# A change to a kernel

A Trainium2 kernel in raw Bass. Each change is traced through the code before it is run; then its result is given, and at the end why.

## The inputs

From the reference program:

~~~python
kernel_name = 'mk_conv_seq_d2_conv_nchw512_r2_c64233'
~~~

The reference program's inputs, by name, type and shape:

~~~text
x: float32 [8, 256, 48, 48]
L0_conv_Wk: float32 [256, 256]
L0_conv_bk: float32 [256]
L0_conv_Wq: float32 [256, 256]
L0_conv_bq: float32 [256]
L0_conv_Wv: float32 [256, 256]
L0_conv_bv: float32 [256]
L0_conv_Wp: float32 [256, 256]
L0_conv_bp: float32 [256]
L1_conv_w_qkv: float32 [768, 256]
L1_conv_w_dw: float32 [768, 1, 5, 5]
L1_conv_w_pw: float32 [96, 8, 8]
L1_conv_w_proj: float32 [256, 512]
L1_conv_bn_gamma: float32 [256]
L1_conv_bn_beta: float32 [256]
~~~

## The kernel

This version passes the check below. Parts that the changes do not touch are left out, as marked.

~~~python
from contextlib import ExitStack
import concourse.bass as bass
from concourse import mybir
from concourse.alu_op_type import AluOpType as ALU
ACT = mybir.ActivationFunctionType
F32 = mybir.dt.float32
F32R = mybir.dt.float32r
AX = mybir.AxisListType
P = 128
NIMG, C, H, W = 8, 256, 48, 48
HW = H * W
CT = C // P
CHUNK = 8 * W
NCH = HW // CHUNK
HEADS0, HD0 = 8, 32
PAIR = 2 * P
NPAIR = HW // PAIR
DIM, SCALE5, PAD = 8, 5, 2
HP, WP = H + 2 * PAD, W + 2 * PAD
NU = 6
PARTS = (1, 2, 1, 2, 0, 0)
HALVES = (0, 0, 1, 1, 0, 1)
EPS_ATT, EPS_BN = 1e-15, 1e-5
DY_PE = 3
NSH = 4
HALF = H // 2
RROWS = HALF + DY_PE - 1
DVE_TAPS = [(dy, dx) for dy in range(SCALE5) for dx in range(SCALE5) if not (dy < DY_PE and dx < NSH)]
NT = len(DVE_TAPS)
DG, AG = 10, HW // (2 * P)
DFIRST = PAD * WP - (DG * 2 * P - H * WP) // 2
assert DFIRST >= 0 and DFIRST + DG * 2 * P <= HP * WP and DFIRST + DG * 2 * P >= (PAD + H) * WP
PRODUCTS = ((0, 0, 0), (0, 1, 0), (2, 0, 1), (2, 1, 1))
SEG = (0, DG, DG + AG, 2 * DG + AG)
NTR = 2 * (DG + AG)
def slot_of(product):
    _, source, half = PRODUCTS[product]
    return 2 * source + half
def wait_count(eng, sem, value):
    if isinstance(value, int) and value <= 0:
        return
    eng.wait_ge(sem, value)
def settle(eng, value):
    return value if isinstance(value, int) else eng.snap(value)
def image_of(array, i):
    return array[i] if isinstance(i, int) else array[bass.ds(i, 1)].rearrange("o p c t -> p (o c) t")
def phase_l0(nc, dram, sem):
    with ExitStack() as ctx:
        def sb(name, shape, dtype=F32):
            return ctx.enter_context(nc.sbuf_tensor(name, shape, dtype))
        def ps(name, shape):
            return ctx.enter_context(nc.psum_tensor(name, shape, F32))
# ... lines 53 to 82 left out
        def ebank(n):
            return ep[:, n % 2, :].rearrange("p (t c) -> p t c", t=2)
# ... lines 85 to 92 left out
        NW = 6
        NE = 2 * NPAIR
        NK = CT * NCH
        PIECES = 4
        PIECE = HW // PIECES
        def piece(array, par, s):
            return array[:, par, :, s * PIECE:(s + 1) * PIECE]
        def split_input(eng, par, it):
            eng.wait_ge(x_in[1 - par], (it + 1 + par) * 16)
            return 1 - par
        block = ctx.enter_context(nc.Block())
        @block.sync
        def _(sp):
            for par in range(2):
                sp.dma_start(xs[:, par], dram["x"][par]).then_inc(x_in[par], 16)
                if par == 0:
                    for dst, name in ((wkqv, "wkqv"), (wp, "wp"), (bqv, "bqv"), (bkp, "bkp"),
                                      (ident, "ident"), (mask32, "mask32")):
                        sp.dma_start(dst[:], dram[name]).then_inc(w_in, 16)
            with sp.Fori(0, NIMG // 2 - 1) as it:
                for par in range(2):
                    written = sp.snap((2 * it + par + 1) * NPAIR)
                    stored = sp.snap((it + 1) * 16)
                    here = sp.snap(2 * it + par)
                    there = sp.snap(2 * it + par + 2)
                    sp.wait_ge(x1_done, written)
                    sp.dma_start(image_of(dram["x1"], here),
                                 xs[:, par]).then_inc(x_out[par], 16)
                    sp.wait_ge(x_out[par], stored)
                    sp.dma_start(xs[:, par], image_of(dram["x"], there)).then_inc(x_in[par], 16)
            for par in range(2):
                n = NIMG - 2 + par
                sp.wait_ge(x1_done, (n + 1) * NPAIR)
                sp.dma_start(dram["x1"][n], xs[:, par]).then_inc(x_out[par], 16)
            for par in range(2):
                sp.wait_ge(x_out[par], 16 * NIMG // 2)
# ... lines 129 to 133 left out
            def product3(out, left, right, start, stop):
                (lhi, llo), (rhi, rlo) = left, right
                nc.tensor.matmul(out, lhi, rhi, start=start, stop=False, skip_group_check=True)
                nc.tensor.matmul(out, lhi, rlo, start=False, stop=False, skip_group_check=True)
                return nc.tensor.matmul(out, llo, rhi, start=False, stop=stop, skip_group_check=True)
            def image(n, par):
                def x_part(kc, first, size):
                    return tuple(x[:, par, kc, first:first + size] for x in (xhi, xlo))
                def w_part(kc, first, size):
                    return tuple(w[:, kc, first:first + size] for w in (whi, wlo))
# ... lines 144 to 240 left out
        def _(act):
            act.wait_ge(w_in, 16 * NW)
            nc.scalar.copy(whi[:], wkqv[:]).then_inc(w_hi, 1)
            def high(par, s):
                nc.scalar.copy(piece(xhi, par, s), piece(xs, par, s)).then_inc(hi_ready, 1)
            act.wait_ge(x_in[0], 16)
            for s in range(PIECES):
                high(0, s)
            def image(n, par, it, nxt):
                def exponentials(g):
                    act.wait_ge(e_filled, n * NE + g + 1)
                    wait_count(act, ctx_step, n * NPAIR + g - 1)
                    nc.scalar.copy(ekT[:, g % 2], ebank(g)).then_inc(e_freed, 1)
                def exp_q(g):
                    act.wait_ge(q_shifted, n * NPAIR + g + 1)
                    nc.scalar.activation(qs[:, g], qs[:, g], ACT.Exp).then_inc(q_exp, 1)
                wait_count(act, e_filled, n * NE)
                for g in range(NK):
                    m, c = g // NCH, g % NCH
                    act.wait_ge(k_filled, n * NK + g + 1)
                    nc.scalar.activation(keys[:, m, c * CHUNK:(c + 1) * CHUNK], kx[:, (g + 1) % 2, :CHUNK],
                                         ACT.Identity, bias=bkp[:, 0, m:m + 1]).then_inc(k_freed, 1)
                wait_count(act, rk_ready, n)
                for m in range(CT):
                    act.wait_ge(nmax_ready, n * CT + m + 1)
                    nc.scalar.activation(keys[:, m, :], keys[:, m, :], ACT.Exp, bias=nmax[:, m:m + 1],
                                         accum_out=ksum[:, m:m + 1]).then_inc(exp_done, 1)
                for g in range(NPAIR):
                    if g >= 2:
                        exponentials(g - 2)
                    exp_q(g)
                    if nxt and 5 <= g < 5 + PIECES:
                        if g == 5:
                            wait_count(act, qv_filled, n * NPAIR)
                        high(split_input(act, par, it), g - 5)
                for g in range(NPAIR - 2, NPAIR):
                    exponentials(g)
                act.wait_ge(m_filled, n + 1)
                act.wait_ge(rk_ready, n + 1)
                wait_count(act, mtlo_ready, n)
                wait_count(act, x_filled, n * NPAIR)
                for h in range(CT):
                    last = nc.scalar.activation(mt[:, h], kx[:, 1, h * C:(h + 1) * C], ACT.Copy, scale=rk[:, h:h + 1])
                last.then_inc(mt_ready, 1)
                act.wait_ge(mt_ready, n + 1)
                nc.scalar.copy(mthi[:], mt[:]).then_inc(mthi_ready, 1)
                for g in range(NPAIR):
                    act.wait_ge(e_filled, n * NE + NPAIR + g + 1)
                    wait_count(act, x_filled, n * NPAIR + (g - 1 if g >= 2 else 0))
                    nc.scalar.copy(qnhi[:, g % 2], ebank(NPAIR + g)).then_inc(e_freed, 1)
            for par in range(2):
                image(par, par, 0, True)
            with act.Fori(1, NIMG // 2 - 1) as it:
                for par in range(2):
                    image(2 * it + par, par, it, True)
            for par in range(2):
                image(NIMG - 2 + par, par, NIMG // 2 - 1, par == 0)
        @block.gpsimd
        def _(pool):
            def image(n):
                for g in range(NPAIR):
                    pool.wait_ge(q_recip, n * NPAIR + g + 1)
                    qh = qs[:, g].rearrange("p t h d -> p (t h) d")
                    nc.gpsimd.tensor_tensor(qh, qh, qrc[:, g % 2].rearrange("p (h o) -> p h o", o=1).to_broadcast(
                        [P, 2 * HEADS0, HD0]), ALU.mult).then_inc(q_ready, 1)
            image(0)
            with pool.Fori(1, NIMG) as n:
                image(n)
        @block.vector
        def _(dve):
# ... lines 311 to 313 left out
            def low(n, par, s):
                dve.wait_ge(hi_ready, n * PIECES + s + 1)
                nc.vector.tensor_tensor(piece(xlo, par, s), piece(xs, par, s), piece(xhi, par, s).bitcast(F32),
                                        ALU.subtract).then_inc(lo_ready, 1)
            for s in range(PIECES):
                low(0, 0, s)
            def image(n, par, nxt):
                def values(g):
                    dve.wait_ge(qv_filled, n * NPAIR + g + 1)
# ... lines 323 to 345 left out
                def low_q(g):
                    dve.wait_ge(e_freed, n * NE + NPAIR + g + 1)
                    wait_count(dve, x_filled, n * NPAIR + (g - 1 if g >= 2 else 0))
                    nc.vector.tensor_tensor(qnlo[:, g % 2], ebank(NPAIR + g), qnhi[:, g % 2].bitcast(F32),
                                            ALU.subtract).then_inc(qnlo_ready, 1)
# ... lines 351 to 359 left out
                for m in range(CT):
                    dve.wait_ge(k_freed, n * NK + (m + 1) * NCH)
                    nc.vector.tensor_reduce(nmax[:, m:m + 1], keys[:, m, :], AX.X, ALU.max,
                                            negate=True).then_inc(nmax_ready, 1)
                for g in range(NPAIR):
                    values(g)
# ... lines 366 to 392 left out
def phase_l1(nc, dram, sem, bnst):
    with ExitStack() as ctx:
        def sb(name, shape, dtype=F32):
            return ctx.enter_context(nc.sbuf_tensor(name, shape, dtype))
        def ps(name, shape):
            return ctx.enter_context(nc.psum_tensor(name, shape, F32))
# ... lines 399 to 430 left out
        (w_in, x_in, zeroed, ones_set, w4_ready, pj_filled, pj_freed, rep_in0, rep_in1, tap_done,
         cv_filled, cv_freed, tr_filled, tr_freed, vk_step, vk_freed,
         vkm_ready, dsel_ready, sa_filled, sa_freed, sb_filled, sb_freed, den_filled, den_freed, r_ready,
         bc_filled, bc_freed, rhi_ready, rlo_ready, spread_ready, y_filled, y_freed, bn_done, y_out) = (
            sem(f"l1_{n}") for n in (
                "w_in x_in zeroed ones_set w4_ready pj_filled pj_freed rep_in0 rep_in1 tap_done "
                "cv_filled cv_freed tr_filled tr_freed vk_step vk_freed "
                "vkm_ready dsel_ready sa_filled sa_freed sb_filled sb_freed den_filled den_freed r_ready "
                "bc_filled bc_freed rhi_ready rlo_ready spread_ready y_filled y_freed bn_done y_out").split())
        rep_in = (rep_in0, rep_in1)
        NW = 10
        NDEN = NCH // 2
        BETWEEN = ((0, 1), (2, 3), (4,), (5,), (6,), (7,), (8, 9))
        def padded(b):
            return qpad[:, b, 0:HP * WP].rearrange("p (r c) -> p r c", r=HP)
        def bc_bank(j):
            return (pj if j < 2 else cv)[:, j % 2]
        def y_bank(k):
            return (tr if k % 4 < 2 else cv)[:, k % 2]
        def unit_at(i, u):
            return (i, u) if u < NU else (i + 1, u - NU)
        block = ctx.enter_context(nc.Block())
        @block.sync
        def _(sp):
            sp.dma_start(x1[:], dram["x1"][0]).then_inc(x_in, 16)
            for dst, name in ((wqkv, "wqkv"), (wproj, "wproj"), (pwbd, "pwbd"), (dws, "dws"), (pw4, "pw4"),
                              (dw4, "dw4"), (ident, "ident"), (mask8, "mask8"), (headsel, "headsel"),
                              (acc[:, 0, 0:8 * P].rearrange("p (c j h) -> p c j h", c=2, j=4), "spread")):
                sp.dma_start(dst if name == "spread" else dst[:], dram[name]).then_inc(w_in, 16)
            def image(i, nxt):
                for u in range(NU):
                    v_proj = settle(sp, i * (NU * NCH) + (u + 1) * NCH)
                    v_half = [settle(sp, (NU * i + u - 1) * NCH + 3 * (h + 1))
                              for h in range(2)]
                    if u == 3:
                        v_y = settle(sp, 2 * NCH * i)
                        at = settle(sp, i - 1)
                        if not isinstance(i, int) or i > 0:
                            sp.wait_ge(y_freed, v_y)
                            store_y(at)
                    if u == NU - 1 and nxt:
                        v_x = settle(sp, i * (NU * NCH) + NU * NCH)
                        at = settle(sp, i + 1)
                        sp.wait_ge(pj_filled, v_x)
                        sp.dma_start(x1[:], image_of(dram["x1"], at)).then_inc(x_in, 16)
                    sp.wait_ge(pj_freed, v_proj)
                    for h in range(2):
                        wait_count(sp, cv_filled, v_half[h])
                        for b in range(4):
                            for s in range(NSH):
                                first = h * HALF * WP + s
                                sp.dma_start(rep[32 * s:32 * s + 32, h, b, :],
                                             qpad[32 * b:32 * b + 32, u % 2, first:first + RROWS * WP]
                                             ).then_inc(rep_in[h], 16)
            def store_y(at):
                sp.dma_start(image_of(dram["y"], at), q[:, 0:2, :]).then_inc(y_out, 16)
            image(0, True)
            with sp.Fori(1, NIMG - 1) as i:
                image(i, True)
            image(NIMG - 1, False)
            sp.wait_ge(y_freed, 2 * NCH * NIMG)
            store_y(NIMG - 1)
            sp.wait_ge(y_out, 16 * NIMG)
        @block.tensor
        def _(pe):
            pe.wait_ge(w_in, 16 * NW)
            pe.wait_ge(w4_ready, 1)
            pe.wait_ge(spread_ready, 1)
            def project(i, u):
                if u == 0:
                    pe.wait_ge(x_in, 16 * i + 16)
                for c in range(NCH):
                    g = i * (NU * NCH) + u * NCH + c
                    wait_count(pe, pj_freed, g - 1)
                    if u == 2 and c == 0:
                        wait_count(pe, bc_freed, 4 * NCH * i)
                    for kc in range(CT):
                        mm = nc.tensor.matmul(pj[:, c % 2, :CHUNK], wqkv[:, kc, u, :],
                                              x1[:, kc, c * CHUNK:(c + 1) * CHUNK],
                                              start=(kc == 0), stop=(kc == CT - 1))
                    mm.then_inc(pj_filled, 1)
            def convolve(i, u):
                for c in range(NCH):
                    half, row = c // (NCH // 2), 8 * (c % (NCH // 2))
                    if c % (NCH // 2) == 0:
                        pe.wait_ge(rep_in[half], (i * NU + u + 1) * (16 * 16))
                    wait_count(pe, cv_freed, i * (NU * NCH) + u * NCH + c - 1)
                    if u == 0 and c == 0:
                        wait_count(pe, bc_freed, 4 * NCH * i)
                    if u == 1 and c == 0:
                        wait_count(pe, y_freed, 2 * NCH * i)
                    if c == 0:
                        pe.wait_ge(tap_done, (i * NU + u + 1) * NT)
                    for b in range(4):
                        taps = rep[:, half, b, :].rearrange("p (r c) -> p r c", c=WP)
                        for dy in range(DY_PE):
                            nc.tensor.matmul(cv[32 * b:32 * b + 32, c % 2, :CHUNK], w4[:, 4 * u + b, dy, :],
                                             taps[:, row + dy:row + dy + 8, 0:W],
                                             start=(dy == 0), stop=False, skip_group_check=True)
                    mm = nc.tensor.matmul(cv[:, c % 2, :CHUNK], pwbd[:, u, :], acc[:, u % 2, c * CHUNK:(c + 1) * CHUNK],
                                          start=False, stop=True, skip_group_check=True)
                    mm.then_inc(cv_filled, 1)
            def product(i, p, groups):
                u, source, half = PRODUCTS[p]
                last = (DG if source == 0 else AG) - 1
                base = i * NTR + SEG[p]
                def step(g):
                    pe.wait_ge(tr_freed, base + g + 1)
                    if g == 0:
                        wait_count(pe, vk_freed, i * 4 + p)
                        pe.wait_ge(ones_set, 1)
                    for t in range(2):
                        mm = nc.tensor.matmul(vk[:, 0:P + 1], kT[:, g % 2, t, :], vT[:, g % 2, t, :],
                                              start=(g == 0 and t == 0), stop=(g == last and t == 1))
                    mm.then_inc(vk_step, 1)
                for g in groups:
                    if g == 0 and source == 0:
                        pe.wait_ge(pj_freed, i * (NU * NCH) + (u + 2) * NCH)
                    if g == 0 and source == 1:
                        pe.wait_ge(cv_freed, i * (NU * NCH) + (u + 2) * NCH)
                    wait_count(pe, tr_freed, base + (g - 1 if g >= 2 else 0))
                    if g == 0 and p:
                        wait_count(pe, y_freed, 2 * NCH * i)
                    for t in range(2):
                        for kv in range(2):
                            if source == 0:
                                first = DFIRST + (2 * g + t) * P
                                src = qpad[:, kv, first:first + P]
                            else:
                                src = kva[:, kv, (2 * g + t) * P:(2 * g + t + 1) * P]
                            mm = nc.tensor.transpose(tr[:, g % 2, (2 * kv + t) * P:(2 * kv + t + 1) * P], src, ident[:])
                    mm.then_inc(tr_filled, 1)
                    if g >= 1:
                        step(g - 1)
                    if g == last:
                        step(g)
            def turn_product(i, p):
                pe.wait_ge(vkm_ready, 4 * i + p + 1)
                wait_count(pe, sb_freed, 4 * i + p)
                nc.tensor.transpose(ao[:, 0:P], vkm[:, p % 2, :], ident[:]).then_inc(sa_filled, 1)
            def project_product(i, p):
                pe.wait_ge(sa_freed, 4 * i + p + 1)
                nc.tensor.matmul(ao[:, P:P + C], vkmT[:, p % 2, :], wproj[:, slot_of(p), :],
                                 start=True, stop=True, skip_group_check=True).then_inc(sb_filled, 1)
            def denominators(i, d):
                if d == 0:
                    pe.wait_ge(sb_freed, 4 * i + 4)
                    pe.wait_ge(dsel_ready, 4 * i + 4)
                    pe.wait_ge(cv_freed, (i + 1) * NU * NCH)
                else:
                    pe.wait_ge(den_freed, i * NDEN + d)
                for j in range(4):
                    for e in range(2):
                        c = 2 * d + e
                        mm = nc.tensor.matmul(ao[32 * j:32 * j + 32, 0:CHUNK], dsel[:, j, e, :],
                                              q[:, j, c * CHUNK:(c + 1) * CHUNK], start=(e == 0), stop=(e == 1),
                                              skip_group_check=True)
                mm.then_inc(den_filled, 1)
            def attend(i, between):
                denominators(i, 0)
                if between:
                    product(i + 1, 0, BETWEEN[0])
                for c in range(NCH):
                    d = c // 2
                    if c % 2 == 0 and d + 1 < NDEN:
                        denominators(i, d + 1)
                    if c % 2 == 0:
                        pe.wait_ge(rhi_ready, i * NDEN + d + 1)
                        pe.wait_ge(rlo_ready, i * NDEN + d + 1)
                    for j in range(4):
                        if c >= 1:
                            pe.wait_ge(bc_freed, 4 * NCH * i + 4 * c + j - 3)
                        elif j == 0 and between:
                            pe.wait_ge(pj_freed, (i + 1) * (NU * NCH) + 2 * NCH)
                        nc.tensor.matmul(bc_bank(j)[:, :CHUNK], spread[:, c % 2, j, :], rhi[:, d % 2, :],
                                         start=True, stop=False)
                        nc.tensor.matmul(bc_bank(j)[:, :CHUNK], spread[:, c % 2, j, :], rlo[:, d % 2, :],
                                         start=False, stop=True).then_inc(bc_filled, 1)
                    if between:
                        product(i + 1, 0, BETWEEN[c + 1])
            def output(i, between):
                pe.wait_ge(bc_freed, 4 * NCH * (i + 1))
                if between:
                    pe.wait_ge(tr_freed, (i + 1) * NTR + DG)
                    pe.wait_ge(cv_freed, (i + 1) * (NU * NCH) + NCH)
                for c in range(NCH):
                    for m in range(CT):
                        k = 2 * c + m
                        if c >= 2:
                            pe.wait_ge(y_freed, 2 * NCH * i + k - 3)
                        for j in range(4):
                            mm = nc.tensor.matmul(y_bank(k)[:, :CHUNK], mt[:, j, m * P:(m + 1) * P],
                                                  q[:, j, c * CHUNK:(c + 1) * CHUNK], start=(j == 0), stop=(j == 3))
                        mm.then_inc(y_filled, 1)
            def image(i, prev, nxt):
                for u in range(NU):
                    if u == 0:
                        if prev:
                            attend(i - 1, True)
                        else:
                            product(i, 0, range(DG))
                    if u == 2:
                        product(i, 2, range(DG))
                    if u == 3:
                        turn_product(i, 2)
                    if u == 2:
                        turn_product(i, 1)
                    convolve(i, u)
                    if u + 2 < NU or nxt:
                        project(*unit_at(i, u + 2))
                    if u == 0 and prev:
                        output(i - 1, True)
                    if u == 0:
                        turn_product(i, 0)
                        project_product(i, 0)
                    if u == 1:
                        product(i, 1, range(AG))
                    if u == 2:
                        project_product(i, 1)
                    if u == 3:
                        project_product(i, 2)
                        product(i, 3, range(AG))
                    if u == 4:
                        turn_product(i, 3)
                    if u == 5:
                        project_product(i, 3)
            project(0, 0)
            project(0, 1)
            image(0, False, True)
            with pe.Fori(1, NIMG - 1) as i:
                image(i, True, True)
            image(NIMG - 1, True, False)
            attend(NIMG - 1, False)
            output(NIMG - 1, False)
        @block.scalar
        def _(act):
            act.wait_ge(w_in, 16 * NW)
            nc.scalar.copy(spread[:], acc[:, 0, 0:8 * P].rearrange("p (c j h) -> p c j h", c=2, j=4)
                           ).then_inc(spread_ready, 1)
            act.wait_ge(zeroed, 1)
            def project(i, u):
                if not (isinstance(i, int) and i == 0 and u < 2):
                    act.wait_ge(tap_done, (i * NU + u - 1) * NT)
                    for h in range(2):
                        act.wait_ge(rep_in[h], (i * NU + u - 1) * 256)
                    if u in (0, 1):
                        act.wait_ge(tr_filled, i * NTR)
                    if u in (2, 3):
                        act.wait_ge(tr_filled, i * NTR + DG)
                    if u in (4, 5):
                        act.wait_ge(tr_filled, i * NTR + SEG[3])
                        if not (isinstance(i, int) and i == 0):
                            act.wait_ge(y_filled, 2 * NCH * i)
                        wait_count(act, bn_done, 2 * NCH * i)
                        wait_count(act, y_out, 16 * i)
                for c in range(NCH):
                    act.wait_ge(pj_filled, i * (NU * NCH) + u * NCH + c + 1)
                    src = pj[:, c % 2, :CHUNK]
                    if PARTS[u] == 0:
                        nc.scalar.activation(q[:, HALVES[u], c * CHUNK:(c + 1) * CHUNK], src, ACT.Relu)
                    dst = padded(u % 2)[:, PAD + 8 * c:PAD + 8 * c + 8, PAD:PAD + W]
                    nc.scalar.copy(dst, src.rearrange("p (r c) -> p r c", c=W)).then_inc(pj_freed, 1)
            def convolve(i, u):
                if u < 4:
                    wait_count(act, tr_filled, i * NTR + (SEG[2] if u >= 2 else 0))
                elif not (isinstance(i, int) and i == 0):
                    act.wait_ge(y_filled, 2 * NCH * i)
                for c in range(NCH):
                    act.wait_ge(cv_filled, i * (NU * NCH) + u * NCH + c + 1)
                    span = slice(c * CHUNK, (c + 1) * CHUNK)
                    if PARTS[u] == 0:
                        dst = q[:, 2 + HALVES[u], span]
                    else:
                        dst = kva[:, PARTS[u] - 1, span]
                    nc.scalar.activation(dst, cv[:, c % 2, :CHUNK], ACT.Copy if PARTS[u] == 2 else ACT.Relu
                                         ).then_inc(cv_freed, 1)
            def product(i, p, groups):
                _, source, _ = PRODUCTS[p]
                last = (DG if source == 0 else AG) - 1
                base = i * NTR + SEG[p]
                for g in groups:
                    act.wait_ge(tr_filled, base + g + 1)
                    wait_count(act, vk_step, base + (g - 1 if g >= 2 else 0))
                    bank = tr[:, g % 2, :].rearrange("p (x t c) -> p x t c", x=2, t=2)
                    nc.scalar.activation(kT[:, g % 2], bank[:, 0], ACT.Relu)
                    nc.scalar.copy(vT[:, g % 2, :, 0:P], bank[:, 1]).then_inc(tr_freed, 1)
                    if g == last:
                        act.wait_ge(vk_step, base + last + 1)
                        wait_count(act, dsel_ready, 4 * i + p - 1)
                        nc.scalar.copy(vkraw[:, p % 2, :], vk[:, 0:P + 1]).then_inc(vk_freed, 1)
            def attend(i, between):
                for d in range(NDEN):
                    if between:
                        product(i + 1, 0, BETWEEN[0] if d == 0 else BETWEEN[2 * d - 1] + BETWEEN[2 * d])
                    act.wait_ge(r_ready, i * NDEN + d + 1)
                    wait_count(act, bc_filled, 4 * NCH * i + (8 if d == 2 else 0))
                    nc.scalar.copy(rhi[:, d % 2, :], rcp[:, d * CHUNK:(d + 1) * CHUNK]).then_inc(rhi_ready, 1)
                if between:
                    product(i + 1, 0, BETWEEN[2 * NDEN - 1] + BETWEEN[2 * NDEN])
            def turn_product(i, p):
                act.wait_ge(sa_filled, 4 * i + p + 1)
                nc.scalar.copy(vkmT[:, p % 2, :], ao[:, 0:P]).then_inc(sa_freed, 1)
            def project_product(i, p):
                act.wait_ge(sb_filled, 4 * i + p + 1)
                if not (isinstance(i, int) and i == 0):
                    act.wait_ge(y_filled, 2 * NCH * i)
                nc.scalar.copy(mt[:, slot_of(p), :], ao[:, P:P + C]).then_inc(sb_freed, 1)
            def output(i):
                for c in range(NCH):
                    for m in range(CT):
                        act.wait_ge(y_filled, 2 * NCH * i + 2 * c + 2)
                        nc.scalar.copy(q[:, m, c * CHUNK:(c + 1) * CHUNK], y_bank(2 * c + m)[:, :CHUNK]
                                       ).then_inc(y_freed, 1)
            def image(i, prev, nxt):
                for u in range(NU):
                    if u == 0:
                        if prev:
                            attend(i - 1, True)
                        else:
                            product(i, 0, range(DG))
                    if u == 2:
                        product(i, 2, range(DG))
                    if u == 3:
                        turn_product(i, 2)
                    if u == 2:
                        turn_product(i, 1)
                    convolve(i, u)
                    if u + 2 < NU or nxt:
                        project(*unit_at(i, u + 2))
                    if u == 0 and prev:
                        output(i - 1)
                    if u == 0:
                        turn_product(i, 0)
                        project_product(i, 0)
                    if u == 1:
                        product(i, 1, range(AG))
                    if u == 2:
                        project_product(i, 1)
                    if u == 3:
                        project_product(i, 2)
                        product(i, 3, range(AG))
                    if u == 4:
                        turn_product(i, 3)
                    if u == 5:
                        project_product(i, 3)
            project(0, 0)
            project(0, 1)
            image(0, False, True)
            with act.Fori(1, NIMG - 1) as i:
                image(i, True, True)
            image(NIMG - 1, True, False)
            attend(NIMG - 1, False)
            output(NIMG - 1)
        @block.gpsimd
        def _(pool):
            nc.gpsimd.memset(qpad[:], 0.0).then_inc(zeroed, 1)
            nc.gpsimd.memset(vT[:, :, :, P:P + 1], 1.0).then_inc(ones_set, 1)
            pool.wait_ge(w_in, 16 * NW)
            def image(i):
                for p in range(4):
                    pool.wait_ge(vk_freed, 4 * i + p + 1)
                    if p >= 2:
                        pool.wait_ge(sa_filled, 4 * i + p - 1)
                    else:
                        wait_count(pool, sa_filled, 4 * i)
                    nc.gpsimd.tensor_tensor(vkm[:, p % 2, :], vkraw[:, p % 2, 0:P], mask8[:], ALU.mult).then_inc(vkm_ready, 1)
                    wait_count(pool, den_filled, NDEN * i)
                    nc.gpsimd.tensor_tensor(dsel[:, slot_of(p)].rearrange("p e h -> p (e h)"),
                                            headsel[:].rearrange("p e h -> p (e h)"),
                                            vkraw[:, p % 2, P:P + 1].to_broadcast([P, 64]), ALU.mult
                                            ).then_inc(dsel_ready, 1)
            def attend(i):
                for d in range(NDEN):
                    pool.wait_ge(rhi_ready, i * NDEN + d + 1)
                    wait_count(pool, bc_filled, 4 * NCH * i + (8 if d == 2 else 0))
                    nc.gpsimd.tensor_tensor(rlo[:, d % 2, :], rcp[:, d * CHUNK:(d + 1) * CHUNK],
                                            rhi[:, d % 2, :].bitcast(F32), ALU.subtract).then_inc(rlo_ready, 1)
            image(0)
            with pool.Fori(1, NIMG) as i:
                attend(i - 1)
                image(i)
            attend(NIMG - 1)
        @block.vector
        def _(dve):
            dve.wait_ge(w_in, 16 * NW)
            dve.wait_ge(spread_ready, 1)
            nc.vector.tensor_tensor(w4[:], pw4[:].rearrange("p b (o c) -> p b o c", o=1).to_broadcast([P, NU * 4, DY_PE, 32]),
                                    dw4[:].rearrange("p b (r o) -> p b r o", o=1).to_broadcast([P, NU * 4, DY_PE, 32]),
                                    ALU.mult).then_inc(w4_ready, 1)
            def taps(i, u):
                dve.wait_ge(pj_freed, i * (NU * NCH) + (u + 1) * NCH)
                wait_count(dve, cv_filled, (i * NU + u - 1) * NCH)
                a = acc[:, u % 2].rearrange("p (r c) -> p r c", c=W)
                for k, (dy, dx) in enumerate(DVE_TAPS):
                    src = padded(u % 2)[:, dy:dy + H, dx:dx + W]
                    w = dws[:, u, SCALE5 * dy + dx:SCALE5 * dy + dx + 1]
                    if k == 0:
                        op = nc.vector.tensor_scalar(a, src, w, None, ALU.mult)
                    else:
                        dve.wait_ge(tap_done, (i * NU + u) * NT + k)
                        op = nc.vector.scalar_tensor_tensor(out=a, in0=src, scalar=w, in1=a, op0=ALU.mult, op1=ALU.add)
                    op.then_inc(tap_done, 1)
            def reciprocals(i, d):
                dve.wait_ge(den_filled, i * NDEN + d + 1)
                r = rcp[:, d * CHUNK:(d + 1) * CHUNK]
                nc.vector.tensor_scalar(r, ao[:, 0:CHUNK], EPS_ATT, None, ALU.add).then_inc(den_freed, 1)
                dve.wait_ge(den_freed, i * NDEN + d + 1)
                nc.vector.reciprocal(r, r).then_inc(r_ready, 1)
            def attend(i):
                reciprocals(i, 0)
                for c in range(NCH):
                    if c % 2 == 0 and c // 2 + 1 < NDEN:
                        reciprocals(i, c // 2 + 1)
                    for j in range(4):
                        k = 4 * c + j
                        dve.wait_ge(bc_filled, 4 * NCH * i + k + 1)
                        qc = q[:, j, c * CHUNK:(c + 1) * CHUNK]
                        nc.vector.tensor_tensor(qc, qc, bc_bank(j)[:, :CHUNK], ALU.mult).then_inc(bc_freed, 1)
            def statistics(i):
                for c in range(NCH):
                    for m in range(CT):
                        dve.wait_ge(y_freed, 2 * NCH * i + 2 * c + m + 1)
                        nc.vector.bn_stats(bnst_at(i, m, c), q[:, m, c * CHUNK:(c + 1) * CHUNK]).then_inc(bn_done, 1)
            def bnst_at(i, m, c):
                if isinstance(i, int):
                    return bnst[:, m, i, c, :]
                return bnst[:, m, bass.ds(i, 1), c, :].rearrange("p o s -> p (o s)")
            def image(i, prev):
                taps(i, 0)
                if prev:
                    attend(i - 1)
                taps(i, 1)
                taps(i, 2)
                if prev:
                    statistics(i - 1)
                for u in range(3, NU):
                    taps(i, u)
            image(0, False)
            with dve.Fori(1, NIMG) as i:
                image(i, True)
            attend(NIMG - 1)
            statistics(NIMG - 1)
def phase_out(nc, dram, sem, bnst):
    with ExitStack() as ctx:
        def sb(name, shape):
            return ctx.enter_context(nc.sbuf_tensor(name, shape, F32))
        RING = 4
# ... lines 878 to 893 left out
        def _(sp):
            sp.dma_start(gb[:], dram["gb"]).then_inc(g_in, 16)
            for n in range(NIMG):
                r = n % RING
                if n >= RING:
                    sp.wait_ge(store[r], 16 * (n // RING))
                sp.dma_start(yb[:, r], dram["y"][n]).then_inc(load[r], 16)
                sp.dma_start(xb[:, r], dram["x1"][n]).then_inc(load[r], 16)
        @block.gpsimd
        def _(pool):
            for n in range(NIMG):
                r = n % RING
                pool.wait_ge(summed, n + 1)
                pool.dma_start(dram["out"][n], yb[:, r]).then_inc(store[r], 16)
            for r in range(RING):
                pool.wait_ge(store[r], 16 * (NIMG // RING))
        @block.scalar
        def _(act):
            act.wait_ge(stat, CT + 1)
            nc.scalar.activation(rt[:], ve[:], ACT.Sqrt).then_inc(root, 1)
            act.wait_ge(stat, CT + 9)
            for n in range(NIMG):
                r = n % RING
                act.wait_ge(load[r], 32 * (n // RING + 1))
                for m in range(CT):
                    last = nc.scalar.activation(yb[:, r, m], yb[:, r, m], ACT.Identity, bias=sh[:, m:m + 1], scale=sc[:, m:m + 1])
                last.then_inc(scaled, 1)
        @block.vector
        def _(dve):
            done = [0]
            def step(op):
                done[0] += 1
                op.then_inc(stat, 1)
                dve.wait_ge(stat, done[0])
            for m in range(CT):
                step(nc.vector.bn_aggr(agg[:, m], bnst[:, m].rearrange("p i c s -> p (i c s)")))
            step(nc.vector.tensor_scalar(ve[:], agg[:, :, 1], EPS_BN, None, ALU.add))
            dve.wait_ge(root, 1)
            dve.wait_ge(g_in, 16)
            step(nc.vector.reciprocal(r0[:], rt[:]))
            step(nc.vector.tensor_tensor(t0[:], r0[:], r0[:], ALU.mult))
            step(nc.vector.tensor_tensor(t0[:], t0[:], ve[:], ALU.mult))
            step(nc.vector.tensor_scalar(t0[:], t0[:], -0.5, 1.5, ALU.mult, ALU.add))
            step(nc.vector.tensor_tensor(r0[:], r0[:], t0[:], ALU.mult))
            step(nc.vector.tensor_tensor(sc[:], r0[:], gb[:, 0], ALU.mult))
            step(nc.vector.tensor_tensor(t0[:], agg[:, :, 0], sc[:], ALU.mult))
            nc.vector.tensor_tensor(sh[:], gb[:, 1], t0[:], ALU.subtract).then_inc(stat, 1)
            for n in range(NIMG):
                r = n % RING
                dve.wait_ge(scaled, n + 1)
                nc.vector.tensor_tensor(yb[:, r], yb[:, r], xb[:, r], ALU.add).then_inc(summed, 1)
def build(nc, dram):
    with ExitStack() as ctx:
        def sem(name):
            return ctx.enter_context(nc.semaphore(name))
        bnst = ctx.enter_context(nc.sbuf_tensor("bnst", [P, CT, NIMG, NCH, 6], F32))
# ... lines 950 to 952 left out
def layouts(inputs):
    import numpy as np
    a = {n: np.ascontiguousarray(v) for n, v in inputs.items()}
    def columns(v, parts):
        return v.reshape(parts, P).T
# ... lines 958 to 975 left out
    out["pw4"] = np.tile(blocks.reshape(NU * 4, 32, 32).transpose(1, 0, 2), (NSH, 1, 1))
# ... lines 977 to 992 left out
def kernel(**inputs):
# ... lines 994 to 997 left out
    arrays, dram = {}, {}
    for name, a in layouts(inputs).items():
        arrays[f"in_{name}"] = a
        dram[name] = nc.dram_tensor(f"in_{name}", a.shape, mybir.dt.from_np(a.dtype), kind="ExternalInput").ap()
    for name in ("x1", "y"):
        dram[name] = nc.dram_tensor(f"scratch_{name}", (NIMG, P, CT, HW), F32).ap()
    dram["out"] = nc.dram_tensor("out_0", (NIMG, P, CT, HW), F32, kind="ExternalOutput").ap()
# ... lines 1005 to 1009 left out
~~~

## The check

Each version is built for the chip and then run in the instruction-level simulator with its race detector on. The run must end, and the outputs must be finite and agree with the reference within bounds. A version can fail by a data race, a semaphore race, a deadlock, NaN or inf, wrong values, a read of memory that it has not written, or a refusal by the build. The simulator fills memory that was never written with NaN and refuses most reads of bytes that still belong to an earlier tile.

## Change 1, to the kernel above

~~~diff
--- before.py
+++ after.py
@@ -440,7 +440,8 @@
         rep_in = (rep_in0, rep_in1)
         NW = 10
         NDEN = NCH // 2
-        BETWEEN = ((0, 1), (2, 3), (4,), (5,), (6,), (7,), (8, 9))
+        Y_CHUNKS = {1: (0, 1, 2), 2: (3, 4, 5)}
+        Y_STORED = 3
         def padded(b):
             return qpad[:, b, 0:HP * WP].rearrange("p (r c) -> p r c", r=HP)
         def bc_bank(j):
@@ -462,7 +463,7 @@
                     v_proj = settle(sp, i * (NU * NCH) + (u + 1) * NCH)
                     v_half = [settle(sp, (NU * i + u - 1) * NCH + 3 * (h + 1))
                               for h in range(2)]
-                    if u == 3:
+                    if u == Y_STORED:
                         v_y = settle(sp, 2 * NCH * i)
                         at = settle(sp, i - 1)
                         if not isinstance(i, int) or i > 0:
@@ -483,7 +484,7 @@
                                              qpad[32 * b:32 * b + 32, u % 2, first:first + RROWS * WP]
                                              ).then_inc(rep_in[h], 16)
             def store_y(at):
-                sp.dma_start(image_of(dram["y"], at), q[:, 0:2, :]).then_inc(y_out, 16)
+                sp.dma_start(image_of(dram["y"], at), q[:, 2:4, :]).then_inc(y_out, 16)
             image(0, True)
             with sp.Fori(1, NIMG - 1) as i:
                 image(i, True)
@@ -517,8 +518,8 @@
                     wait_count(pe, cv_freed, i * (NU * NCH) + u * NCH + c - 1)
                     if u == 0 and c == 0:
                         wait_count(pe, bc_freed, 4 * NCH * i)
-                    if u == 1 and c == 0:
-                        wait_count(pe, y_freed, 2 * NCH * i)
+                    if u in (2, 3) and c == 0:
+                        wait_count(pe, y_freed, 2 * NCH * i - (NCH if u == 2 else 0))
                     if c == 0:
                         pe.wait_ge(tap_done, (i * NU + u + 1) * NT)
                     for b in range(4):
@@ -550,7 +551,7 @@
                         pe.wait_ge(cv_freed, i * (NU * NCH) + (u + 2) * NCH)
                     wait_count(pe, tr_freed, base + (g - 1 if g >= 2 else 0))
                     if g == 0 and p:
-                        wait_count(pe, y_freed, 2 * NCH * i)
+                        wait_count(pe, y_freed, 2 * NCH * i - (NCH if p < 3 else 0))
                     for t in range(2):
                         for kv in range(2):
                             if source == 0:
@@ -587,13 +588,15 @@
                                               skip_group_check=True)
                 mm.then_inc(den_filled, 1)
             def attend(i, between):
+                def group(*gs):
+                    if between:
+                        product(i + 1, 0, gs)
                 denominators(i, 0)
-                if between:
-                    product(i + 1, 0, BETWEEN[0])
+                group(0, 1)
+                denominators(i, 1)
+                group(2, 3)
                 for c in range(NCH):
                     d = c // 2
-                    if c % 2 == 0 and d + 1 < NDEN:
-                        denominators(i, d + 1)
                     if c % 2 == 0:
                         pe.wait_ge(rhi_ready, i * NDEN + d + 1)
                         pe.wait_ge(rlo_ready, i * NDEN + d + 1)
@@ -606,17 +609,18 @@
                                          start=True, stop=False)
                         nc.tensor.matmul(bc_bank(j)[:, :CHUNK], spread[:, c % 2, j, :], rlo[:, d % 2, :],
                                          start=False, stop=True).then_inc(bc_filled, 1)
-                    if between:
-                        product(i + 1, 0, BETWEEN[c + 1])
-            def output(i, between):
+                    if c == 0:
+                        denominators(i, 2)
+                    group(c + 4)
+            def output(i, chunks, u):
                 pe.wait_ge(bc_freed, 4 * NCH * (i + 1))
-                if between:
-                    pe.wait_ge(tr_freed, (i + 1) * NTR + DG)
-                    pe.wait_ge(cv_freed, (i + 1) * (NU * NCH) + NCH)
-                for c in range(NCH):
+                if u is not None:
+                    pe.wait_ge(tr_freed, (i + 1) * NTR + (DG if u == 1 else SEG[3]))
+                    pe.wait_ge(cv_freed, (i + 1) * (NU * NCH) + (u + 1) * NCH)
+                for c in chunks:
                     for m in range(CT):
                         k = 2 * c + m
-                        if c >= 2:
+                        if c >= chunks[0] + 2:
                             pe.wait_ge(y_freed, 2 * NCH * i + k - 3)
                         for j in range(4):
                             mm = nc.tensor.matmul(y_bank(k)[:, :CHUNK], mt[:, j, m * P:(m + 1) * P],
@@ -624,34 +628,36 @@
                         mm.then_inc(y_filled, 1)
             def image(i, prev, nxt):
                 for u in range(NU):
-                    if u == 0:
-                        if prev:
-                            attend(i - 1, True)
-                        else:
-                            product(i, 0, range(DG))
+                    if u == 0 and prev:
+                        attend(i - 1, True)
+                    elif u == 0:
+                        product(i, 0, range(DG))
                     if u == 2:
                         product(i, 2, range(DG))
                     if u == 3:
+                        project_product(i, 1)
+                    if u == 5:
+                        turn_product(i, 3)
+                    convolve(i, u)
+                    if u == 2:
+                        if prev:
+                            output(i - 1, Y_CHUNKS[u], u)
+                        project_product(i, 0)
+                    if u == 3:
                         turn_product(i, 2)
+                    if u + 2 < NU or nxt:
+                        project(*unit_at(i, u + 2))
+                    if u == 1:
+                        if prev:
+                            output(i - 1, Y_CHUNKS[u], u)
+                        turn_product(i, 0)
+                        product(i, 1, range(AG))
                     if u == 2:
                         turn_product(i, 1)
-                    convolve(i, u)
-                    if u + 2 < NU or nxt:
-                        project(*unit_at(i, u + 2))
-                    if u == 0 and prev:
-                        output(i - 1, True)
-                    if u == 0:
-                        turn_product(i, 0)
-                        project_product(i, 0)
-                    if u == 1:
-                        product(i, 1, range(AG))
-                    if u == 2:
-                        project_product(i, 1)
                     if u == 3:
                         project_product(i, 2)
+                    if u == 4:
                         product(i, 3, range(AG))
-                    if u == 4:
-                        turn_product(i, 3)
                     if u == 5:
                         project_product(i, 3)
             project(0, 0)
@@ -661,7 +667,7 @@
                 image(i, True, True)
             image(NIMG - 1, True, False)
             attend(NIMG - 1, False)
-            output(NIMG - 1, False)
+            output(NIMG - 1, range(NCH), None)
         @block.scalar
         def _(act):
             act.wait_ge(w_in, 16 * NW)
@@ -674,15 +680,12 @@
                     for h in range(2):
                         act.wait_ge(rep_in[h], (i * NU + u - 1) * 256)
                     if u in (0, 1):
-                        act.wait_ge(tr_filled, i * NTR)
+                        act.wait_ge(tr_filled, i * NTR - AG)
                     if u in (2, 3):
                         act.wait_ge(tr_filled, i * NTR + DG)
                     if u in (4, 5):
                         act.wait_ge(tr_filled, i * NTR + SEG[3])
-                        if not (isinstance(i, int) and i == 0):
-                            act.wait_ge(y_filled, 2 * NCH * i)
-                        wait_count(act, bn_done, 2 * NCH * i)
-                        wait_count(act, y_out, 16 * i)
+                        wait_count(act, y_filled, 2 * NCH * i)
                 for c in range(NCH):
                     act.wait_ge(pj_filled, i * (NU * NCH) + u * NCH + c + 1)
                     src = pj[:, c % 2, :CHUNK]
@@ -693,8 +696,9 @@
             def convolve(i, u):
                 if u < 4:
                     wait_count(act, tr_filled, i * NTR + (SEG[2] if u >= 2 else 0))
-                elif not (isinstance(i, int) and i == 0):
-                    act.wait_ge(y_filled, 2 * NCH * i)
+                else:
+                    wait_count(act, bn_done, 2 * NCH * i)
+                    wait_count(act, y_out, 16 * i)
                 for c in range(NCH):
                     act.wait_ge(cv_filled, i * (NU * NCH) + u * NCH + c + 1)
                     span = slice(c * CHUNK, (c + 1) * CHUNK)
@@ -719,14 +723,15 @@
                         wait_count(act, dsel_ready, 4 * i + p - 1)
                         nc.scalar.copy(vkraw[:, p % 2, :], vk[:, 0:P + 1]).then_inc(vk_freed, 1)
             def attend(i, between):
+                groups = ((0, 1), (2, 3), (4, 5, 6))
                 for d in range(NDEN):
                     if between:
-                        product(i + 1, 0, BETWEEN[0] if d == 0 else BETWEEN[2 * d - 1] + BETWEEN[2 * d])
+                        product(i + 1, 0, groups[d])
                     act.wait_ge(r_ready, i * NDEN + d + 1)
                     wait_count(act, bc_filled, 4 * NCH * i + (8 if d == 2 else 0))
                     nc.scalar.copy(rhi[:, d % 2, :], rcp[:, d * CHUNK:(d + 1) * CHUNK]).then_inc(rhi_ready, 1)
                 if between:
-                    product(i + 1, 0, BETWEEN[2 * NDEN - 1] + BETWEEN[2 * NDEN])
+                    product(i + 1, 0, range(groups[-1][-1] + 1, DG))
             def turn_product(i, p):
                 act.wait_ge(sa_filled, 4 * i + p + 1)
                 nc.scalar.copy(vkmT[:, p % 2, :], ao[:, 0:P]).then_inc(sa_freed, 1)
@@ -735,42 +740,44 @@
                 if not (isinstance(i, int) and i == 0):
                     act.wait_ge(y_filled, 2 * NCH * i)
                 nc.scalar.copy(mt[:, slot_of(p), :], ao[:, P:P + C]).then_inc(sb_freed, 1)
-            def output(i):
-                for c in range(NCH):
+            def output(i, chunks):
+                for c in chunks:
                     for m in range(CT):
                         act.wait_ge(y_filled, 2 * NCH * i + 2 * c + 2)
-                        nc.scalar.copy(q[:, m, c * CHUNK:(c + 1) * CHUNK], y_bank(2 * c + m)[:, :CHUNK]
+                        nc.scalar.copy(q[:, 2 + m, c * CHUNK:(c + 1) * CHUNK], y_bank(2 * c + m)[:, :CHUNK]
                                        ).then_inc(y_freed, 1)
             def image(i, prev, nxt):
                 for u in range(NU):
-                    if u == 0:
-                        if prev:
-                            attend(i - 1, True)
-                        else:
-                            product(i, 0, range(DG))
+                    if u == 0 and prev:
+                        attend(i - 1, True)
+                    elif u == 0:
+                        product(i, 0, range(DG))
                     if u == 2:
                         product(i, 2, range(DG))
                     if u == 3:
+                        project_product(i, 1)
+                    if u == 5:
+                        turn_product(i, 3)
+                    convolve(i, u)
+                    if u == 2:
+                        if prev:
+                            output(i - 1, Y_CHUNKS[u])
+                        project_product(i, 0)
+                    if u == 3:
                         turn_product(i, 2)
+                    if u + 2 < NU or nxt:
+                        project(*unit_at(i, u + 2))
+                    if u == 1:
+                        if prev:
+                            output(i - 1, Y_CHUNKS[u])
+                        turn_product(i, 0)
+                        product(i, 1, range(AG))
                     if u == 2:
                         turn_product(i, 1)
-                    convolve(i, u)
-                    if u + 2 < NU or nxt:
-                        project(*unit_at(i, u + 2))
-                    if u == 0 and prev:
-                        output(i - 1)
-                    if u == 0:
-                        turn_product(i, 0)
-                        project_product(i, 0)
-                    if u == 1:
-                        product(i, 1, range(AG))
-                    if u == 2:
-                        project_product(i, 1)
                     if u == 3:
                         project_product(i, 2)
+                    if u == 4:
                         product(i, 3, range(AG))
-                    if u == 4:
-                        turn_product(i, 3)
                     if u == 5:
                         project_product(i, 3)
             project(0, 0)
@@ -780,7 +787,7 @@
                 image(i, True, True)
             image(NIMG - 1, True, False)
             attend(NIMG - 1, False)
-            output(NIMG - 1)
+            output(NIMG - 1, range(NCH))
         @block.gpsimd
         def _(pool):
             nc.gpsimd.memset(qpad[:], 0.0).then_inc(zeroed, 1)
@@ -850,7 +857,7 @@
                 for c in range(NCH):
                     for m in range(CT):
                         dve.wait_ge(y_freed, 2 * NCH * i + 2 * c + m + 1)
-                        nc.vector.bn_stats(bnst_at(i, m, c), q[:, m, c * CHUNK:(c + 1) * CHUNK]).then_inc(bn_done, 1)
+                        nc.vector.bn_stats(bnst_at(i, m, c), q[:, 2 + m, c * CHUNK:(c + 1) * CHUNK]).then_inc(bn_done, 1)
             def bnst_at(i, m, c):
                 if isinstance(i, int):
                     return bnst[:, m, i, c, :]
@@ -859,12 +866,10 @@
                 taps(i, 0)
                 if prev:
                     attend(i - 1)
-                taps(i, 1)
-                taps(i, 2)
-                if prev:
-                    statistics(i - 1)
-                for u in range(3, NU):
+                for u in range(1, NU):
                     taps(i, u)
+                    if u == 3 and prev:
+                        statistics(i - 1)
             image(0, False)
             with dve.Fori(1, NIMG) as i:
                 image(i, True)
~~~

### Trace

1. The diff, hunk by hunk.
 - Names: `BETWEEN` goes; `Y_CHUNKS` (1: chunks 0-2, 2: chunks 3-5) and `Y_STORED = 3` come.
 - SP: the store condition is renamed; `store_y` reads `q[:, 2:4]` instead of `q[:, 0:2]`.
 - PE `convolve`: the `y_freed` wait moves from u=1 to u=2 (12i-6) and u=3 (12i). Banks `cv`.
 - PE `product`: `y_freed` wait is 12i-6 for p<3, 12i for p=3. Banks `tr`.
 - - PE `attend`: `denominators` 2 is issued earlier; groups are redistributed. `ao`, `pj`, `cv`, `tr`.
 - PE `output`: split in two; new `tr_freed`/`cv_freed` counts. PE `image`: turn, project and product calls are reordered. The tail call gets new arguments.
 - ACT `project`: units 0/1 wait `i * NTR - AG`; units 4/5 lose `bn_done` and `y_out`. ACT `convolve`: units 4/5 wait `bn_done`, `y_out`, not `y_filled`.
 - ACT `attend`, `output` (writes `q[:, 2 + m]`), `image` and tail: matching changes.
 - DVE: `statistics` reads `q[:, 2 + m]` and runs after `taps(i, 3)`.
 Constants: NCH=6, NU=6, DG=10, AG=9, SEG=(0,10,19,29), NTR=38, NDEN=3, NT=13.

2. Order of `image(i)` on PE: attend(i-1), conv0, proj2 | conv1, proj3, output chunks 0-2, turn0, product1 | product2, conv2, output chunks 3-5, pp0, proj4, turn1 | pp1, conv3, turn2, proj5, pp2 | conv4, proj(i+1,0), product3 | turn3, conv5, proj(i+1,1), pp3. ACT has the identical sequence. Products run 0,1,2,3, so bases 0,10,19,29 match running `tr_filled`. Turns and projections alternate t0,p0,...,t3,p3, which matches `sb_freed >= 4i + p` and `sa_freed >= 4i + p + 1`.

3. Does the new attend block? PE: den0, g0,g1, den1, g2,g3, c0, den2, g4, c1, g5, c2, g6, c3, g7, c4, g8, c5, g9. ACT: g0,g1, rhi0, g2,g3, rhi1, g4-g6, rhi2, g7-g9. den1 needs `den_freed` 3i+1, given by DVE `reciprocals(i,0)`. PE g3 runs step(2), needing ACT g2, which sits behind r_ready 1 only. PE g5 needs ACT g4, behind r_ready 2; DVE gives that from den1, already issued. den2 needs den_freed 3i+2, given before DVE turns to c=0. DVE asks for den_filled 3i+3 at c=2, and PE issued den2 after c0. PE c4 needs rhi 3; ACT reaches it after g6, which PE issued after c2, and `bc_filled` 24i+8 is met by c0,c1. PE g7 runs step(6), freed by ACT g6. No cycle.

4. Early denominators: could they read a `q` chunk already scaled? den1 reads chunks 2,3 and den2 reads 4,5. DVE scales chunk 2 only after reciprocals(i,2), hence after den2. Closed. The single `ao` bank is rewritten only after `den_freed` for the previous d.

5. Output at u=1 (i=1, y of image 0): waits are `bc_freed` 24, `tr_freed` 38+10, `cv_freed` 36+12. Chunk 0 uses tr[0],tr[1]; chunk 1 cv[0],cv[1]; chunk 2 tr again, k=4 waiting y_freed 1, k=5 waiting 2. Product0 and conv1 are freed by then. Then product1 writes `tr` after y_freed 12-6=6, exactly chunks 0-2. Conv2 writes `cv` after the same 6.

6. Output at u=2: `tr_freed` 38+29 is product2 finished, `cv_freed` 36+18 is conv2 finished. Chunk 3 uses cv, chunk 4 tr, chunk 5 cv with k=10 waiting y_freed 7 and k=11 waiting 8: k=6,7 released. Conv3 waits 12i and product3 waits 12i. For i=0 the value -6 or 0 is skipped by `wait_count`. In the tail, `chunks[0]` is 0 so the wait starts at c=2; product3's tr banks were released through its own `step(last)` wait on tr_freed, and `cv` through `denominators`' `cv_freed` and the bc_freed wait.

7. Is `q` overwritten between the two halves of output? Chunks 3-5 of all four j are still needed at u=2. ACT output at u=1 writes only chunks 0-2 of slots 2,3, each after y_filled counts both m of that chunk. proj4 writes `q[:,0]` after output, with `wait_count(act, y_filled, 2 * NCH * i)`. Nothing else touches it.

8. proj4/5 no longer wait for `bn_done` or `y_out`: they write slots 0,1, and y now sits in 2,3. Conv4/5 write slots 2,3 after `bn_done` 12i and `y_out` 16i. The y_filled order was already observed by the same ACT stream in proj4. The final and per-image stores, `bn_stats` and ACT copies all name slots 2,3, so the values agree.

9. Can those waits be reached? SP at u=3 waits y_freed 12i before sending unit 3's `rep`; y_freed 12i comes from output at u=2, ahead of conv3, which needs that rep. DVE does taps3, then statistics, then taps4; y output at u=2 needs only taps2. ACT conv4 needs bn_done, met without taps4. The next store needs y_freed 12(i+1), after ACT's y_out wait, so one store at a time feeds that semaphore and the 16 counts, which the Trainium skill's DMA page says mean landed only in full, are unmixed.

10. qpad. proj(i+1,0) at u=4 precedes product3, so the old count 38(i+1) would block; the new 38(i+1)-9 = 38i+29 is product2 filled, the last transposing reader of qpad. Product3 reads `kva`. Taps and rep waits still cover units 4 and 5. proj4 waits for 38i+29, reached at the start of u=2.

11. kva: conv2 waits tr_filled 38i+19, product1 already issued. Conv0 of the next image waits 38(i+1), product3 issued at u=4. Product3 waits cv_freed 36i+24, conv3 done. Units 4,5 do not write kva.

12. Pool: vkm p=2 needs sa_filled 4i+1 (turn0 at u=1) and p=3 needs 4i+2 (turn1 at u=2). ACT product2's end waits dsel_ready 4i+1, from Pool p=0, whose den_filled 3i was met in attend. turn3 at u=5 follows product3. `mt`: pp0 on ACT follows the second output half and waits y_filled 12i, so old weights survive both halves. `ao` between turn0 and pp0 has no other writer, and PE's pp waits for `sa_freed`.

13. x1: SP loads the next image after pj_filled 36i+36, from proj5 at u=3. PE wants it at u=4 after conv4; SP sends unit 4's rep first, needing only conv3. Closed. No new operand shape or memory space arises: `q` already has four slots, used by `q[:, 2 + HALVES[u], span]`. No use of `BETWEEN` is left in the printed code.

14. Weighing: no fault found. The riskiest new access is y placed in `q[:, 2:4]` while the second half of output is pending and conv4 is to follow; it is closed by per-chunk `y_filled` waits and by `wait_count(act, bn_done, ...)` with `wait_count(act, y_out, ...)` in `convolve`. The forecast is a pass.

Verdict before the run: it passes the check (chance of passing: 91 in 100).

### Result

The version passed the check.

## Why change 1 passed

A near version deadlocked:

~~~text
DeadlockException: Deadlock detected!
simulate(): machine quiescent with 37 timeline(s) still parked — deadlock:
  Core 0: ACT waits for PE, PE waits for ACT.
  The program has branches, so an instruction said to be still to come may never run.
  Core 0: ACT is stuck at I-9329 (EventSemaphore, just before kernel.py:691): l1_tr_filled (Sem146) is 29 and must be >= 38. PE I-6141 (Matmult, kernel.py:562) would add 1, but comes 12 instructions after I-6125, where PE is stuck; 84 more instructions would add to it.
  Core 0: PE is stuck at I-6125 
~~~

From that version to this one (the hunks that bear on the fault; 2 others are left out):

~~~diff
--- before.py
+++ after.py
@@ -677,5 +681,5 @@
                         act.wait_ge(rep_in[h], (i * NU + u - 1) * 256)
                     if u in (0, 1):
-                        act.wait_ge(tr_filled, i * NTR)
+                        act.wait_ge(tr_filled, i * NTR - AG)
                     if u in (2, 3):
                         act.wait_ge(tr_filled, i * NTR + DG)
~~~

The version holds most narrowly where the next image's projection enters `qpad` before product 3 has been transposed. Both engines run `project(*unit_at(i, u + 2))` at u=4, which is unit 0 of image i+1, and only afterwards `product(i, 3, range(AG))`.

ACT may then wait only for transposes already issued. `act.wait_ge(tr_filled, i * NTR - AG)` gives 38 - 9 = 29 for image 1, the end of product 2. That count also protects the data: product 2 is the last product with source 0, which reads `qpad`, while product 3 reads `kva`. Waiting for 29 therefore loses no cover.

The near version kept `act.wait_ge(tr_filled, i * NTR)` with the same order at u=4. Its message shows that state: `l1_tr_filled` is 29 and must be >= 38. The nine missing increments are product 3's, and the named PE Matmult that would add one comes after the instruction where PE is stuck.

That PE wait is cut off in the message. It is likely `wait_count(pe, pj_freed, g - 1)` inside `project`: with ACT parked, no chunk of the new unit is freed, so the third chunk needs 37 against 36.

The rule comes from the code: a wait must not count increments that the other engine issues only behind work this engine has still to release. The cycle is confirmed by the message.

The trace in hindsight. The forecast was right. Step 10 decided it: it derived 38i+29, said that the old count "would block", and named product 2 as the last transposing reader of `qpad`. The near run shows the same 29 against 38. The pass settles, for the simulator, the doubts on the split `output` with its 12i-6 and 12i waits, the reuse of `q[:, 2:4]`, and the order of turns and projections. Step 13's four slots of `q` rest on its printed uses, since the allocation is left out. Behaviour on a chip is not run.

To carry over. When work is moved behind a projection on both engines, recount each cumulative semaphore wait inside that projection. It must not count increments that the other engine issues only behind work this engine has still to release, and the waits together must still cover the last reader of the buffer that the projection overwrites.
